# A change to a kernel

A Trainium2 kernel in raw Bass. Each change is traced through the code before it is run; then its result is given, and at the end why.

## The inputs

From the reference program:

~~~python
kernel_name = 'mk_seq_preln_d2_jaxref_r8_7bec94'
~~~

The reference program's inputs, by name, type and shape:

~~~text
L0_attn_hidden_states: float32 [2, 512, 256]
L0_attn_k_cache: float32 [2, 512, 16, 16]
L0_attn_v_cache: float32 [2, 512, 16, 16]
L0_attn_cos: float32 [2, 512, 16]
L0_attn_sin: float32 [2, 512, 16]
L0_attn_Wq: float32 [256, 256]
L0_attn_Wk: float32 [256, 256]
L0_attn_Wv: float32 [256, 256]
L0_attn_Wo: float32 [256, 256]
L0_attn_Wg: float32 [256, 256]
L0_attn_Wb: float32 [256, 16]
L0_attn_conv_wq: float32 [256, 4]
L0_attn_conv_wk: float32 [256, 4]
L0_attn_conv_wv: float32 [256, 4]
L0_attn_norm_w: float32 [16]
L0_ffn_gate_w: float32 [8, 256]
L0_ffn_expert_fc1: float32 [8, 176, 256]
L0_ffn_expert_fc2: float32 [8, 176, 256]
L0_ffn_expert_proj: float32 [8, 256, 176]
L0_ffn_shared_fc1: float32 [704, 256]
L0_ffn_shared_fc2: float32 [704, 256]
L0_ffn_shared_proj: float32 [256, 704]
L0_ffn_shared_gate_w: float32 [1, 256]
L1_attn_Wqkv: float32 [256, 2560]
L1_attn_Wo: float32 [2048, 256]
L1_ffn_gate_w: float32 [16, 256]
L1_ffn_w_gate: float32 [16, 176, 256]
L1_ffn_w_up: float32 [16, 176, 256]
L1_ffn_w_down: float32 [16, 256, 176]
~~~

## The kernel

This version passes the check below. Parts that the changes do not touch are left out, as marked.

~~~python
from contextlib import ExitStack
import numpy as np
import concourse.bass as bass
from concourse import mybir
P = 128
BATCH, SEQ, DIM = 2, 512, 256
TOK = BATCH * SEQ
NT = TOK // P
KD = DIM // P
HALF = TOK // 2
EPS = 1e-5
H0, D0, CONV = 16, 16, 4
# ... lines 13 to 23 left out
MOE = [(8, 2, 176, 704), (16, 6, 176, 0)]
MOE_TILES = [-(-(e * f + s) // P) for e, k, f, s in MOE]
MOE_GATES = [e + (1 if s else 0) for e, k, f, s in MOE]
PIECES = 3
SHARED = MOE[0][0] * MOE[0][2] // P
CAP = TOK
NB = (TOK * MOE[0][1] + MOE[0][0] * (P - 1)) // P
WE = 2 * KD * MOE[0][2] + 2 * DIM
# ... lines 32 to 37 left out
AX = mybir.AxisListType
class Signal:
    def __init__(self, sem):
        self.sem, self.n = sem, 0
    def by(self, instruction, k=1):
        self.n += k
        return instruction.then_inc(self.sem, k)
def build(nc, io):
    ctx = ExitStack()
    with ctx:
        def sb(name, shape, dt=F32):
            return ctx.enter_context(nc.sbuf_tensor(name, shape, dt))
        def sem(name):
# ... lines 51 to 57 stand in the diff
        headmask = sb("headmask", [P, P])
        stats = sb("stats", [P, NT, 6])
        mv = sb("mv", [P, NT, 2])
        std = sb("std", [P, NT])
        rstd = sb("rstd", [P, NT])
        eps_ln = sb("eps_ln", [P, 1])
        warm = sb("warm", [P, 10])
        rw = [sb(f"rw{s}", [P, KD, MOE_GATES[s]]) for s in range(2)]
        tri = [sb(f"tri{s}", [P, MOE[s][0] ** 2]) for s in range(2)]
        w0 = sb("w0", [P, 5, KD, DIM])
        wo0 = sb("wo0", [P, KD, DIM])
        conv_w = sb("conv_w", [P, 3, KD, CONV])
        norm_w = sb("norm_w", [P, 1])
        arena = sb("arena", [P, ARENA])
# ... lines 72 to 79 left out
        consts = [(wo0, "wo0"), (norm_w, "norm_w"), (causal_t, "causal_t"), (tri[0], "tri0"), (rw[0], "rw0"),
                  (tri[1], "tri1"), (rw[1], "rw1")]
        n_const = 16 * len(consts)
        ln_st, ln_mv, ln_rs = (Signal(sem(f"ln_{n}")) for n in ("st", "mv", "rs"))
        ln_std, ln_xn, ln_tp, ln_xT = (sem(f"ln_{n}") for n in ("std", "xn", "tp", "xT"))
        class Norm:
            def dve(self, dve, arrived):
                for half in range(2):
                    tiles = range(half * 4, half * 4 + 4)
                    for n in tiles:
                        if n % 2 == 0:
                            dve.wait_ge(arrived[n // 2].sem, 16)
                        ln_st.by(nc.vector.bn_stats(stats[:, n, :], x_sb[:, n, :]))
                    for n in tiles:
                        dve.wait_ge(ln_st.sem, n + 1)
                        ln_mv.by(nc.vector.bn_aggr(mv[:, n, :], stats[:, n, :]))
                    tiles = slice(half * 4, half * 4 + 4)
                    dve.wait_ge(ln_std, half + 1)
                    ln_rs.by(nc.vector.reciprocal(rstd[:, tiles], std[:, tiles]))
                    dve.wait_ge(ln_rs.sem, half + 1)
                    for n in range(half * 4, half * 4 + 4):
                        nc.vector.tensor_scalar(xn[:, n, :], x_sb[:, n, :], mv[:, n, 0:1], rstd[:, n:n + 1],
                                                ALU.subtract, ALU.mult).then_inc(ln_xn, 1)
            def act_std(self, act, half):
                tiles = slice(half * 4, half * 4 + 4)
                act.wait_ge(ln_mv.sem, 4 * half + 4)
                nc.scalar.activation(std[:, tiles], mv[:, tiles, 1], ACT.Sqrt, bias=eps_ln[:]).then_inc(ln_std, 1)
            def act_turn(self, act, half):
                for k in range(KD):
                    q = half * KD + k
                    act.wait_ge(ln_tp, q + 1)
                    nc.scalar.copy(xnT[:, k, half * HALF:(half + 1) * HALF], bank[q][:]).then_inc(ln_xT, 1)
            def pe_turn(self, pe, half):
                pe.wait_ge(ln_xn, 4 * (half + 1))
                for k in range(KD):
                    q = half * KD + k
                    for j in range(4):
                        mm = nc.tensor.transpose(bank[q][:, j * P:(j + 1) * P],
                                                 xn[:, half * 4 + j, k * P:(k + 1) * P], ident[:])
# ... lines 119 to 125 stand in the diff
            warm=warm, xnT=xnT, xn=xn, ident=ident, headmask=headmask, w0=w0, wo0=wo0, conv_w=conv_w, norm_w=norm_w,
            x_sb=x_sb, s_xres=s_xres, s_wk=s_wk, s_wr=s_wr, s_cst=s_cst, n_cst=32, s_id=s_id, s_const=s_const,
            n_const=n_const, ln_xT=ln_xT, ln_xn=ln_xn, norm=norm))
        block = ctx.enter_context(nc.Block())
        @block.sync
        def _(sp):
            for j in range(2):
                sp.dma_start(x_sb[:, 2 * j:2 * j + 2, :], io["x"][:, 2 * j:2 * j + 2, :]).then_inc(s_x[j].sem, 16)
            sp.dma_start(ident[:], io["ident"]).then_inc(s_id.sem, 16)
            for j in range(2, 4):
                sp.dma_start(x_sb[:, 2 * j:2 * j + 2, :], io["x"][:, 2 * j:2 * j + 2, :]).then_inc(s_x[j].sem, 16)
            sp.dma_start(w0[:, 0:2], io["w0"][:, 0:2]).then_inc(s_wk.sem, 16)
# ... lines 138 to 140 left out
            sp.dma_start(w0[:, 2:5], io["w0"][:, 2:5]).then_inc(s_wr.sem, 16)
# ... lines 142 to 146 left out
        def _(pool):
            pool.memset(eps_ln[:], EPS).then_inc(s_eps, 1)
# ... lines 149 to 167 left out
        def _(dve):
            norm.dve(dve, s_x)
            attn0.dve(dve)
# ... lines 171 to 178 stand in the diff
    def at(off, n):
        assert off + n <= ARENA
        return arena[:, off:off + n]
# ... lines 182 to 184 left out
    cb = at(4096, 1536).rearrange("p (r n) -> p r n", r=3)
# ... lines 186 to 190 left out
    qr, rt, ru, on, oT = (at(16912 + SEQ * i, SEQ) for i in range(5))
# ... lines 192 to 194 left out
    wo = at(22560, 2 * DIM).rearrange("p (r n) -> p r n", r=2)
    NW = 5
    w_gu = at(35204, NW * 2 * KD * P).rearrange("p (r n) -> p r n", r=NW)
    w_dn = at(35204 + NW * 512, NW * DIM).rearrange("p (r n) -> p r n", r=NW)
    cwT = w0[:].rearrange("p t k n -> p (t k n)")[:, 0:1024].rearrange("p (r n) -> p r n", r=2)
# ... lines 200 to 206 stand in the diff
    bhT = at(16384, 512).rearrange("p (r j n) -> p r j n", r=2, j=2)
    yo = at(16896, 768).rearrange("p (r n) -> p r n", r=3)
    xg1 = at(26624, NT * DIM).rearrange("p (n d) -> p n d", n=NT)
# ... lines 210 to 219 stand in the diff
            for name, n in (("mk", 64), ("mks", 16), ("pos", 64), ("gp", 64), ("tk", 64), ("sf", 8), ("gf", 16), ("wk", 16),
                            ("nb", E), ("cb", E), ("ce", E), ("dl", E), ("over", E * E), ("prod", E * E),
                            ("ge", NB * E), ("ej", NB), ("cs", NB), ("row", NB)):
                names[name] = at(base, n)
                base += n
            v4 = lambda a: a.rearrange("p (r t e) -> p r t e", r=2, e=E)
            self.mk, self.pos, self.gp, self.tk = (v4(names[n]) for n in ("mk", "pos", "gp", "tk"))
            self.mks = names["mks"].rearrange("p (r e) -> p r e", r=2)
            self.sf = names["sf"].rearrange("p (k t) -> p k t", k=2)
            self.gf = names["gf"].rearrange("p (r k t) -> p r k t", r=2, k=2)
            self.wk = names["wk"].rearrange("p (r k t) -> p r k t", r=2, k=2)
            self.nb, self.cb, self.ce, self.dl = (names[n] for n in ("nb", "cb", "ce", "dl"))
            self.over, self.prod = (names[n].rearrange("p (i j) -> p i j", i=E) for n in ("over", "prod"))
            self.ge = names["ge"].rearrange("p (b e) -> p b e", e=E)
            self.ej, self.cs, self.row = (names[n] for n in ("ej", "cs", "row"))
    dp = Dispatch(4736)
    class Scratch:
        def __init__(self, s, base):
            E, NE = MOE[s][0], MOE_GATES[s]
            sizes = [4 * E, 4 * E, 12, 4 * NE, 4 * E * E, 4 * E * E]
            offs = [base + sum(sizes[:i]) for i in range(len(sizes))]
            lg, ex, sm, cw, gt, eq = (at(o, n) for o, n in zip(offs, sizes))
            v3 = lambda a, n: a.rearrange("p (t e) -> p t e", e=n)
            self.lg, self.ex, self.cw, self.sm = v3(lg, E), v3(ex, E), v3(cw, NE), sm.rearrange("p (a t) -> p a t", a=3)
            self.gt, self.eq = (a.rearrange("p (t i j) -> p t i j", t=4, i=E) for a in (gt, eq))
            self.gtf, self.eqf = gt, eq
    scr = [Scratch(0, 5472), Scratch(0, 4096), Scratch(1, 24000)]
    scr.append(scr[2])
# ... lines 248 to 267 left out
    def cuts_of(s, i):
        E, _, F, _ = MOE[s]
# ... lines 270 to 272 left out
    NBL = [16 * ((NB - j + 2) // 3) for j in range(3)]
# ... lines 274 to 293 left out
    order = ["k0", "q0"]
# ... lines 295 to 304 left out
    s_cb = [sem(f"moe_cb{j}") for j in range(3)]
    s_lg, s_sub, s_cw, s_ct, s_cwT = (sem(f"moe_{n}") for n in ("lg", "sub", "cw", "ct", "cwT"))
    s_r, s_exp = Signal(sem("moe_r")), Signal(sem("moe_exp"))
    s_pg, s_pu, s_silu, s_mu, s_h, s_pd = (sem(f"moe_{n}") for n in ("pg", "pu", "silu", "mu", "h", "pd"))
    s_cs, s_one, s_k, s_v, s_ve, s_q, s_rot, s_qr = (sem(f"a1_{n}") for n in ("cs", "one", "k", "v", "ve", "q", "rot", "qr"))
# ... lines 310 to 315 left out
    s_pl, s_pf, s_tab, s_zf, s_rows, s_we = (sem(f"ds_{n}") for n in ("pl", "pf", "tab", "zf", "rows", "we"))
    MK, PS, SX = (1, 4), (2, 5), (3, 6)
# ... lines 318 to 325 stand in the diff
    class Rest:
        def ln_stats(self, dve, e):
            sl = 2 * (e % 4)
            dve.wait_ge(s_xres.sem, LN_RES[e])
            for i, n in enumerate(LN[e]):
                ln_st.by(nc.vector.bn_stats(stats[:, sl + i, :], x_sb[:, n, :]))
            dve.wait_ge(ln_st.sem, ln_st.n)
            for i in range(2):
                ln_mv.by(nc.vector.bn_aggr(mv[:, sl + i, :], stats[:, sl + i, :]))
        def ln_std(self, act, e):
            sl = 2 * (e % 4)
            act.wait_ge(ln_mv.sem, NT + 2 * e + 2)
            nc.scalar.activation(std[:, sl:sl + 2], mv[:, sl:sl + 2, 1], ACT.Sqrt, bias=eps_ln[:]).then_inc(ln_std, 1)
        def ln_norm(self, dve, e):
            sl = 2 * (e % 4)
            dve.wait_ge(ln_std, 2 + e + 1)
            ln_rs.by(nc.vector.reciprocal(rstd[:, sl:sl + 2], std[:, sl:sl + 2]))
# ... lines 343 to 345 left out
            for i, n in enumerate(LN[e]):
                nc.vector.tensor_scalar(xn[:, n, :], x_sb[:, n, :], mv[:, sl + i, 0:1], rstd[:, sl + i:sl + i + 1],
                                        ALU.subtract, ALU.mult).then_inc(ln_xn, 1)
        def ln_turn(self, pe, e):
            pe.wait_ge(ln_xn, NT + 2 * e + 2)
            for k in range(KD):
                for i, n in enumerate(LN[e]):
                    mm = nc.tensor.transpose(LN_BANK[e][:, (2 * k + i) * P:(2 * k + i + 1) * P],
                                             xn[:, n, k * P:(k + 1) * P], ident[:])
            mm.then_inc(ln_tp, 1)
        def ln_evac(self, act, e):
            act.wait_ge(ln_tp, 4 + e + 1)
            if e < 4:
                v6 = xnT[:].rearrange("p k (g b u x) -> p k g b u x", g=2, b=BATCH, u=2)
# ... lines 360 to 375 left out
        def step(self, dve, ins):
            s_r.by(ins)
            dve.wait_ge(s_r.sem, s_r.n)
        def route_a(self, dve, r):
# ... lines 380 to 384 left out
            nc.vector.tensor_tensor(c.lg[:], ps, c.sm[:, 0, :].unsqueeze(2).to_broadcast([P, 4, E]),
                                    ALU.subtract).then_inc(s_sub, 1)
# ... lines 387 to 394 left out
        def route_b1(self, dve, r):
            s = RT[r][0]
            E, c, step = MOE[s][0], scr[r], self.step
# ... lines 398 to 405 left out
        def route_b2(self, dve, r):
            s = RT[r][0]
            E, c, step = MOE[s][0], scr[r], self.step
# ... lines 409 to 411 left out
        def route_b3(self, dve, r):
            s = RT[r][0]
            E, K, c, step = MOE[s][0], MOE[s][1], scr[r], self.step
            step(dve, nc.vector.tensor_reduce(c.lg[:], c.gt[:], AX.X, ALU.add))
            if s == 0:
                step(dve, nc.vector.tensor_scalar(dp.mk[:, r, :, :], c.lg[:], float(K), None, ALU.is_lt))
                nc.vector.tensor_reduce(dp.mks[:, r, :], dp.mk[:, r, :, :].rearrange("p t e -> p e t"), AX.X,
                                        ALU.add).then_inc(s_pl, 1)
# ... lines 420 to 436 left out
        def places(self, pe, r):
            bk, E, o = bank[7], MOE[0][0], 32 * r
            pe.wait_ge(s_one, 4)
# ... lines 440 to 444 left out
            mm = nc.tensor.matmul(bk[:, o:o + 32], causal_t[:], dp.mk[:, r, :, :].rearrange("p t e -> p (t e)"),
                                  start=True, stop=False, skip_group_check=True)
            for l in range(3):
                mm = nc.tensor.matmul(bk[:, o + E * (l + 1):o + 32].rearrange("p (t e) -> p t e", e=E), ones[:],
                                      dp.mk[:, r, l:l + 1, :].to_broadcast([P, 3 - l, E]),
                                      start=False, stop=(r == 0 and l == 2), skip_group_check=True)
            if r == 1:
                mm = nc.tensor.matmul(bk[:, o:o + 32].rearrange("p (t e) -> p t e", e=E), ones[:],
                                      dp.mks[:, 0:1, :].to_broadcast([P, 4, E]), start=False, stop=True, skip_group_check=True)
                for q in range(2):
                    mm = nc.tensor.matmul(bk[:, 64:64 + E], ones[:], dp.mks[:, q, :], start=(q == 0), stop=(q == 1),
                                          skip_group_check=True)
            mm.then_inc(s_pf, 1)
        def place_read(self, dve, r):
            dve.wait_ge(s_pf, r + 1)
            ps = bank[7][:, 32 * r:32 * r + 32].rearrange("p (t e) -> p t e", e=8)
            nc.vector.tensor_tensor(dp.pos[:, r, :, :], ps, c_base[:].unsqueeze(1).to_broadcast([P, 4, 8]),
                                    ALU.add).then_inc(s_pl, 1)
        def place_rows(self, dve, r):
            c, step = scr[r], self.step
            dve.wait_ge(s_pl, PS[r])
            for k in range(2):
                ins = nc.vector.scalar_tensor_tensor(out=dp.tk[:, k, :, :], in0=c.lg[:], scalar=float(k), in1=dp.pos[:, r, :, :],
                                                     op0=ALU.is_equal, op1=ALU.mult)
# ... lines 469 to 474 stand in the diff
                                                     op0=ALU.is_equal, op1=ALU.mult)
                s_r.by(ins)
            dve.wait_ge(s_r.sem, s_r.n)
            step(dve, nc.vector.tensor_reduce(dp.wk[:, r, :, :], dp.tk, AX.X, ALU.add))
        def block_table(self, dve):
            E, step = MOE[0][0], self.step
            bc = lambda a: a.unsqueeze(1).to_broadcast([P, E, E])
            step(dve, nc.vector.tensor_tensor(dp.over, bank[7][:, 64:64 + E].unsqueeze(2).to_broadcast([P, E, E]), bc(c_edge[:]),
                                              ALU.is_gt))
            step(dve, nc.vector.tensor_reduce(dp.nb, dp.over, AX.X, ALU.add))
            step(dve, nc.vector.tensor_tensor(dp.prod, tri[0][:].rearrange("p (i j) -> p i j", i=E), bc(dp.nb), ALU.mult))
            step(dve, nc.vector.tensor_reduce(dp.cb, dp.prod, AX.X, ALU.add))
            step(dve, nc.vector.tensor_tensor(dp.ce, dp.cb, dp.nb, ALU.add))
            row = c_row[:].unsqueeze(2).to_broadcast([P, NB, E])
            step(dve, nc.vector.tensor_tensor(dp.ge, row, dp.ce.unsqueeze(1).to_broadcast([P, NB, E]), ALU.is_ge))
            step(dve, nc.vector.tensor_reduce(dp.ej, dp.ge, AX.X, ALU.add))
            step(dve, nc.vector.tensor_tensor(dp.ge, dp.ge, dp.nb.unsqueeze(1).to_broadcast([P, NB, E]), ALU.mult))
            step(dve, nc.vector.tensor_reduce(dp.cs, dp.ge, AX.X, ALU.add))
            step(dve, nc.vector.scalar_tensor_tensor(out=dp.row, in0=dp.ej, scalar=float(CAP // P), in1=dp.cs,
                                                     op0=ALU.mult, op1=ALU.subtract))
# ... lines 495 to 514 stand in the diff
                pe.wait_ge(s_sy, 1)
            else:
                pe.wait_ge(s_bxe, j)
            for k in range(KD):
                mm = nc.tensor.transpose(b_x[:, k * P:(k + 1) * P], xg[:, j % 3, k * P:(k + 1) * P], ident[:])
            mm.then_inc(s_bx, 1)
        def block_gate_up(self, pe, j, off):
# ... lines 522 to 529 left out
            w = w_all[:, bass.ds(off, 2 * KD * FE)].rearrange("p (y k n) -> p k y n", y=2, k=KD)
# ... lines 531 to 534 left out
        def block_hidden(self, pe, j):
# ... lines 536 to 540 left out
            for q in range(2):
                mm = nc.tensor.transpose(b_h[0:HB, q * P:(q + 1) * P], bh[:, j % 2, q * HB:(q + 1) * HB], ident[:])
            mm.then_inc(s_bt, 1)
        def block_down(self, pe, j, off):
# ... lines 545 to 547 left out
            else:
                pe.wait_ge(s_bye, j)
            w = w_all[0:HB, 2 * KD * FE:][:, bass.ds(off, 2 * DIM)].rearrange("p (q n) -> p q n", q=2)
            for q in range(2):
                mm = nc.tensor.matmul(b_yb[:, 0:DIM], bhT[0:HB, j % 2, q, :], w[:, q, :], start=(q == 0), stop=(q == 1))
            mm.then_inc(s_bd, 1)
        def block_x(self, act, j):
# ... lines 555 to 557 left out
            nc.scalar.copy(xgT[:, j % 2, :, :], b_x[:, 0:DIM].rearrange("p (k n) -> p k n", k=KD)).then_inc(s_bxe, 1)
# ... lines 559 to 561 left out
                act.wait_ge(s_bm, j - 1)
            nc.scalar.activation(bs[:, j % 2, :], b_gu[j % 2][:, 0:FE], ACT.Silu).then_inc(s_bsi, 1)
# ... lines 564 to 574 stand in the diff
            if j >= 2:
                dve.wait_ge(s_bt, j - 1)
            nc.vector.tensor_tensor(bh[:, j % 2, :], bs[:, j % 2, :], b_gu[j % 2][:, FE:2 * FE], ALU.mult).then_inc(s_bm, 1)
# ... lines 578 to 582 left out
        def add_shared(self, dve, half, b):
            for l in (0, 1) if b == 0 else (2, 3):
                n = b * 4 + 2 * half + l % 2
                ins = nc.vector.scalar_tensor_tensor(out=x_sb[:, n, :], in0=Y[0][half][l // 2][:, (l % 2) * DIM:(l % 2 + 1) * DIM],
# ... lines 587 to 593 stand in the diff
                    b, half, u = n // 4, n // 2 % 2, n % 2
                    src = (xn, xg1)[k]
                    ins = nc.vector.scalar_tensor_tensor(out=x_sb[:, n, :], in0=src[:, n, :],
                                                         scalar=dp.wk[:, half, k, 2 * b + u:2 * b + u + 1], in1=x_sb[:, n, :],
                                                         op0=ALU.mult, op1=ALU.add)
                    if k == 0:
                        s_cx.by(ins)
                if k == 0:
                    dve.wait_ge(s_cx.sem, s_cx.n)
            s_xres.by(ins)
# ... lines 604 to 615 left out
        def load_cb(self, sp, M):
# ... lines 617 to 620 left out
            for a, b, e in pieces[M]:
                src = cw_dram[2 * s + half, e:e + 1, c0:c0 + n].to_broadcast([b - a, n])
                sp.dma_start(cb[a:b, M % 3, 0:n], src).then_inc(s_cb[M % 3], 16)
# ... lines 624 to 627 left out
        def sp(self, sp, attn0):
            sp.wait_ge(attn0.s_ft, 8)
            for L in range(NW):
# ... lines 631 to 639 stand in the diff
                for a, b, e in cuts_of(0, i):
                    o = e * WE + i * P + a - e * FE
                    dst = w_all[:, e * WE:e * WE + 2 * KD * FE].rearrange("p (q n) -> p q n", n=FE)
                    sp.dma_start(dst[:, :, i * P + a - e * FE:i * P + b - e * FE],
                                 io["w_gu0"][i].rearrange("p (q n) -> p q n", n=P)[:, :, a:b]).then_inc(s_we, 16)
            back = io["w_dn0"].rearrange("i p d -> (i p) d")
            for e in range(MOE[0][0]):
                dst = w_all[0:HB, e * WE + 2 * KD * FE:(e + 1) * WE].rearrange("p (q d) -> p q d", q=2)
                sp.dma_start(dst, back[e * FE:(e + 1) * FE, :].rearrange("(q p) d -> p q d", p=HB)).then_inc(s_we, 16)
# ... lines 649 to 656 left out
                self.load_dn(sp, L)
            sp.wait_ge(s_rows, SC)
            sp.wait_ge(s_tab, 2)
# ... lines 660 to 665 stand in the diff
                    for L in range(F0B, F0B + NW - 1):
                        self.load_gu(sp, L)
                        self.load_dn(sp, L)
                if j == 5:
# ... lines 670 to 675 stand in the diff
                    sp.dma_start(wq[:, n % 2], io["wq1"][(n + 2) % HQ]).then_inc(s_wq[n % 2], 16)
                if 1 <= n < NH - 1:
                    sp.wait_ge(s_y, n)
# ... lines 679 to 684 left out
            for M in range(F1, F1END):
# ... lines 686 to 693 left out
                if M == F1H1 + 4:
                    sp.wait_ge(s_xres.sem, 14)
                    sp.dma_start(io["out"][:, 0:4, :], x_sb[:, 0:4, :]).then_inc(s_out, 16)
            for q in range(2):
                sp.wait_ge(s_xres.sem, 15 + q)
                sp.dma_start(io["out"][:, 4 + 2 * q:6 + 2 * q, :], x_sb[:, 4 + 2 * q:6 + 2 * q, :]).then_inc(s_out, 16)
            sp.wait_ge(s_out, 48)
        def pool(self, pool):
            pool.wait_ge(s_const.sem, n_const)
            pool.memset(ones[:], 1.0).then_inc(s_one, 1)
            nc.gpsimd.iota(c_base[:], [[CAP, 8]], base=-1, channel_multiplier=0,
                           allow_small_or_imprecise_dtypes=True).then_inc(s_one, 1)
            nc.gpsimd.iota(c_edge[:], [[P, 8]], base=0, channel_multiplier=0,
# ... lines 707 to 712 stand in the diff
                pool.wait_ge(ln_xn, NT + 4 * r + 4)
# ... lines 714 to 729 stand in the diff
                for o, gap in ((0, 512), (P_OFF[3], P)):
                    blocks = pr[:, o:o + 2 * gap].rearrange("p (a n) -> p a n", a=2)[:, :, 0:P]
                    nc.gpsimd.tensor_tensor(blocks, blocks, causal_t[:].unsqueeze(1).to_broadcast([P, 2, P]),
# ... lines 733 to 738 left out
        def gate(self, pe, M, attn0):
# ... lines 740 to 753 left out
            elif M == F0B + 1:
                pe.wait_ge(s_bm, NB - 1)
            elif M == F0B + 2:
                pe.wait_ge(s_bm, NB)
            elif M == F0B + 3:
                pe.wait_ge(s_bye, NB)
# ... lines 760 to 763 left out
            for k in range(KD):
                mm = nc.tensor.matmul(ring(M)[0][:, 0:n], w_gu[:, slot_of(M), k * P:(k + 1) * P], xnT[:, k, cols],
# ... lines 766 to 783 left out
        def down(self, pe, M, attn0):
# ... lines 785 to 788 left out
            elif M == F0H1:
                pe.wait_ge(s_tab, 2)
# ... lines 791 to 845 left out
        def pe(self, pe, attn0):
# ... lines 847 to 867 left out
            pe.wait_ge(s_tab, 2)
# ... lines 869 to 876 left out
            for j in range(NB):
                if j + 2 < NB:
                    self.block_turn(pe, j + 2)
                if j + 1 < NB:
                    self.block_gate_up(pe, j + 1, off[j + 1])
                if j + 3 < NB:
# ... lines 883 to 887 left out
            self.block_down(pe, NB - 1, off[NB - 1])
# ... lines 889 to 903 left out
            self.values(pe, 0, b_s[0])
            pe.wait_ge(s_rot, rots("k0"))
# ... lines 906 to 912 stand in the diff
                if n in (4, 5):
                    self.ln_turn(pe, 2 + n)
# ... lines 915 to 1005 left out
        def act(self, act, attn0):
# ... lines 1007 to 1019 left out
            self.block_x(act, 0)
            self.block_silu(act, 0)
            self.block_x(act, 1)
# ... lines 1023 to 1038 stand in the diff
                    self.ready(ACT.Sqrt)
                    self.ln_std(act, 4)
                if M == F0END - 3:
# ... lines 1042 to 1091 left out
        def mul(self, dve, M):
# ... lines 1093 to 1102 left out
            dve.wait_ge(s_cb[M % 3], cb_n[M])
            dve.wait_ge(s_pd, M - 2)
            nc.vector.tensor_tensor(hh[:, M % 3, 0:n], tt[:, M % 2, 0:n], cb[:, M % 3, 0:n], ALU.mult).then_inc(s_h, 1)
        def residual(self, dve, n, src):
            xv = x_sb[:, n:n + 2, :].rearrange("p t c -> p (t c)")
            s_xres.by(nc.vector.tensor_tensor(xv, xv, src[:], ALU.add))
        def rotate(self, dve, name, src, dst):
# ... lines 1110 to 1116 left out
            nc.vector.tensor_tensor(dst, rt, ru, ALU.add).then_inc(s_qr, 1)
# ... lines 1118 to 1123 left out
        def dve(self, dve, attn0):
# ... lines 1125 to 1129 left out
            for M in range(F0B):
# ... lines 1131 to 1135 left out
                if M == 0:
                    self.ln_norm(dve, 2)
                    self.route_b2(dve, 0)
# ... lines 1139 to 1145 stand in the diff
                    self.route_b1(dve, 1)
                    self.route_b2(dve, 1)
                    self.route_b3(dve, 1)
                if M == 3:
# ... lines 1150 to 1156 stand in the diff
                    self.add_shared(dve, 0, 1)
            self.block_mul(dve, 0)
            for j in range(NB):
                if j + 1 < NB:
# ... lines 1161 to 1265 left out
def make_attn0(nc, io, sem, sb, arena, bank, rest, g):
    xnT, xn, ident, headmask, w0, wo0, conv_w, norm_w = (
        g[n] for n in ("xnT", "xn", "ident", "headmask", "w0", "wo0", "conv_w", "norm_w"))
    x_sb, s_xres, s_wk, s_wr, s_cst, s_const, n_const, ln_xT = (
        g[n] for n in ("x_sb", "s_xres", "s_wk", "s_wr", "s_cst", "s_const", "n_const", "ln_xT"))
    def at(off, n):
        assert off + n <= ARENA
        return arena[:, off:off + n]
# ... lines 1274 to 1297 left out
    gate = xn
# ... lines 1299 to 1380 left out
    s_one = sem("a0_one")
# ... lines 1382 to 1426 left out
    class Attn0:
# ... lines 1428 to 1437 left out
        def pe(self, pe):
# ... lines 1439 to 1519 left out
            nc.tensor.transpose(bank[3][:, 0:P], wn[:], ident[:]).then_inc(s_wt, 1)
# ... lines 1521 to 1545 left out
            pe.wait_ge(s_one, 1)
# ... lines 1547 to 1681 left out
        def fin_out(self, pe, t, batches=(0, 1)):
            if 0 in batches:
                pe.wait_ge(s_fte, t + 1)
                pe.wait_ge(s_one, 1 + KD)
# ... lines 1686 to 1691 left out
        def act(self, act):
# ... lines 1693 to 1771 left out
                    nc.scalar.activation(sq[1][:, u // 3, :], qn_[:, u // 3, :], ACT.Square).then_inc(s_sqq, 1)
            act.wait_ge(s_w, 3)
# ... lines 1774 to 1780 stand in the diff
                act.wait_ge(s_ft, i + 1)
                nc.scalar.copy(ftc[:, :, y, r0:r0 + n].rearrange("p u r -> p r u"),
                               b_ft[i % 3][:, 0:n * P].rearrange("p (r u) -> p r u", r=n)).then_inc(s_fta, 1)
            for a in range(KD):
                for u in range(2):
                    ins = nc.scalar.copy(qc[:, a, :].rearrange("p (n v u x) -> p n v u x", n=NT, v=2, u=2)[:, :, :, u, :],
                                         qn_[:, a, :].rearrange("p (n u v x) -> p n u v x", n=NT, v=2, u=2)[:, :, u, :, :])
# ... lines 1788 to 1827 left out
            act.wait_ge(s_one, 1)
# ... lines 1829 to 1879 left out
        def pool(self, pool):
# ... lines 1881 to 1886 left out
            nc.gpsimd.tensor_copy(place[:, :, 0:D0], ident[:].rearrange("p (h d) -> p h d", d=D0)).then_inc(s_one, 1)
# ... lines 1888 to 1911 left out
            for k in range(KD):
                nc.gpsimd.tensor_scalar(wo0[:, k, :], wo0[:, k, :], norm_w[:, 0:1], 1.0, ALU.mult, ALU.mult).then_inc(s_one, 1)
# ... lines 1914 to 1956 left out
            def finish_y(t):
# ... lines 1958 to 1960 left out
                nc.gpsimd.tensor_tensor(fsq.rearrange("p (n d) -> p n d", d=D0), ov,
                                        fst[2].unsqueeze(2).to_broadcast([P, 32, D0]), ALU.mult).then_inc(s_fy, 1)
# ... lines 1963 to 1966 left out
            def scale_v(t):
                pool.wait_ge(s_siv, KD + 4)
                for b in range(BATCH):
                    n = b * 4 + t
                    ins = nc.gpsimd.tensor_tensor(rt[:, n, :, D0:32], rt[:, n, :, D0:32],
# ... lines 1972 to 1984 left out
        def dve(self, dve):
            def taps(q):
                t, a, b = PROJ[q]
                sig, base = (s_cv, 3 * q) if q < 8 else (s_cvv, 3 * (q - 8))
                dst = (kpre, qpre, vc)[t][:, a, b * SEQ:(b + 1) * SEQ]
                dve.wait_ge(s_pe, q + 1)
                for tap in range(CONV - 1):
                    back = CONV - 1 - tap
                    if tap:
                        dve.wait_ge(sig, base + tap)
                    nc.vector.scalar_tensor_tensor(out=dst[:, back:], in0=proj_bank(q)[:, 0:SEQ - back],
                                                   scalar=conv_w[:, t, a, tap:tap + 1], in1=dst[:, back:],
                                                   op0=ALU.mult, op1=ALU.add).then_inc(sig, 1)
            dve.wait_ge(s_cst.sem, g["n_cst"])
            par = headmask[:].rearrange("p (q s x) -> p s q x", s=2, x=D0)[:, :, :, 0]
            nc.vector.tensor_reduce(evod[:], par, AX.X, ALU.add).then_inc(s_w, 1)
# ... lines 2001 to 2031 left out
            nc.vector.tensor_scalar(qn[:], bank[3][:, 0:P], eps_l2c, None, ALU.add).then_inc(s_w, 1)
# ... lines 2033 to 2057 left out
            for m in range(CH + 2):
# ... lines 2059 to 2081 left out
                if i < CH - 1:
                    dve.wait_ge(s_el, el_t[m] - (1 if z >= 1 else 0) - 0 - (0 if z >= 1 else 1))
                    dst = ful[0][:, i + 1:CH, :, 0:w]
                    nc.vector.tensor_tensor(dst, dst, tt, ALU.subtract).then_inc(s_el, 1)
                if z >= 1:
                    dve.wait_ge(s_el, el_z[z] - 1 - (1 if i < CH - 1 else 0))
                    dst = ful[1][:, z:CH, :, 0:z]
                    nc.vector.tensor_tensor(dst, dst, tz, ALU.add).then_inc(s_el, 1)
            dve.wait_ge(s_siv, KD + 4)
            dve.wait_ge(s_srk, 2)
            for n in (0, 4):
                nc.vector.tensor_tensor(rt[:, n, :, D0:32], rt[:, n, :, D0:32],
                                        wz[:, n * H0:(n + 1) * H0].unsqueeze(2).to_broadcast([P, H0, D0]), ALU.mult).then_inc(s_el, 1)
# ... lines 2095 to 2112 left out
            def xye(i):
# ... lines 2114 to 2118 left out
                for v in range(2):
                    o = n * P + v * 64
                    ins = nc.vector.tensor_tensor(xy_to(i, 1, v), xy_from(i, 1)[:, :, v, :, :],
# ... lines 2122 to 2127 left out
            nc.vector.tensor_scalar(qn[:], bank[6][:, 0:P], eps_l2c, 16e-5, ALU.add, ALU.mult).then_inc(s_w, 1)
# ... lines 2129 to 2175 left out
        def fin_ss(self, dve, t):
            dve.wait_ge(s_fsq, t + 1)
            nc.vector.tensor_reduce(fst[2], fsq.rearrange("p (n d) -> p n d", d=D0), AX.X, ALU.add).then_inc(s_fss, 1)
            dve.wait_ge(s_fss, 2 * t + 1)
            nc.vector.scalar_tensor_tensor(out=fst[0].rearrange("p (b h) -> p b h", b=2),
                                           in0=fst[2].rearrange("p (b h) -> p b h", b=2), scalar=1.0 / D0,
                                           in1=qn[:].rearrange("p (b t h) -> p b t h", b=2, t=4)[:, :, t, :],
                                           op0=ALU.mult, op1=ALU.add).then_inc(s_fss, 1)
# ... lines 2184 to 2191 left out
def layouts(inp):
# ... lines 2193 to 2200 left out
    gate = {0: np.concatenate([f("L0_ffn_expert_fc1").reshape(-1, DIM), f("L0_ffn_shared_fc1")]),
            1: f("L1_ffn_w_gate").reshape(-1, DIM)}
    up = {0: np.concatenate([f("L0_ffn_expert_fc2").reshape(-1, DIM), f("L0_ffn_shared_fc2")]),
          1: f("L1_ffn_w_up").reshape(-1, DIM)}
# ... lines 2205 to 2207 left out
    for s in range(2):
        if f"ffn{s}" not in STAGES:
            continue
        E, K, F, S = MOE[s]
# ... lines 2212 to 2224 left out
    same = p[:, None] // D0 == p[None, :] // D0
# ... lines 2226 to 2249 left out
def kernel(**inputs):
# ... lines 2251 to 2254 left out
    io = {n: nc.dram_tensor(f"in_{n}", a.shape, mybir.dt.from_np(a.dtype), kind="ExternalInput").ap()
          for n, a in arrays.items()}
    io["out"] = nc.dram_tensor("out_x", (P, NT, DIM), F32, kind="ExternalOutput").ap()
# ... lines 2258 to 2261 left out
~~~

## The check

Each version is built for the chip and then run in the instruction-level simulator with its race detector on. The run must end, and the outputs must be finite and agree with the reference within bounds. A version can fail by a data race, a semaphore race, a deadlock, NaN or inf, wrong values, a read of memory that it has not written, or a refusal by the build. The simulator fills memory that was never written with NaN and refuses most reads of bytes that still belong to an earlier tile.

## Change 1, to the kernel above

~~~diff
--- before.py
+++ after.py
@@ -51,7 +51,8 @@
             return ctx.enter_context(nc.semaphore(name))
         bank = [ctx.enter_context(nc.psum_tensor(f"bank{i}", [P, 512], F32)) for i in range(8)]
         x_sb = sb("x_sb", [P, NT, DIM])
-        xn = sb("xn", [P, NT, DIM])
+        xnw = sb("xn", [P, NT, DIM + 2])
+        xn = xnw[:, :, 0:DIM]
         xnT = sb("xnT", [P, KD, TOK])
         ident = sb("ident", [P, P])
         causal_t = sb("causal_t", [P, P])
@@ -119,7 +120,7 @@
                     mm.then_inc(ln_tp, 1)
         norm = Norm()
         rest = make_rest(nc, io, sem, sb, arena, bank, dict(
-            x_sb=x_sb, xn=xn, xnT=xnT, ident=ident, causal_t=causal_t, stats=stats, mv=mv, std=std, rstd=rstd,
+            x_sb=x_sb, xn=xn, xnw=xnw, xnT=xnT, ident=ident, causal_t=causal_t, stats=stats, mv=mv, std=std, rstd=rstd,
             eps_ln=eps_ln, warm=warm, rw=rw, tri=tri, w0=w0, s_xres=s_xres, s_const=s_const, n_const=n_const,
             ln_st=ln_st, ln_mv=ln_mv, ln_rs=ln_rs, ln_std=ln_std, ln_xn=ln_xn, ln_tp=ln_tp, ln_xT=ln_xT))
         attn0 = make_attn0(nc, io, sem, sb, arena, bank, rest, dict(
@@ -171,8 +172,8 @@
             rest.dve(dve, attn0)
 def make_rest(nc, io, sem, sb, arena, bank, g):
     warm, spare = g["warm"], iter(range(2, 10))
-    x_sb, xn, xnT, ident, causal_t, stats, mv, std, rstd, eps_ln, rw, tri, w0 = (
-        g[n] for n in ("x_sb", "xn", "xnT", "ident", "causal_t", "stats", "mv", "std", "rstd", "eps_ln", "rw", "tri", "w0"))
+    x_sb, xn, xnw, xnT, ident, causal_t, stats, mv, std, rstd, eps_ln, rw, tri, w0 = (
+        g[n] for n in ("x_sb", "xn", "xnw", "xnT", "ident", "causal_t", "stats", "mv", "std", "rstd", "eps_ln", "rw", "tri", "w0"))
     s_xres, s_const, n_const = g["s_xres"], g["s_const"], g["n_const"]
     ln_st, ln_mv, ln_rs, ln_std, ln_xn, ln_tp, ln_xT = (
         g[n] for n in ("ln_st", "ln_mv", "ln_rs", "ln_std", "ln_xn", "ln_tp", "ln_xT"))
@@ -200,7 +201,7 @@
     rc = sb("rc", [P, KT])
     FE, HB = MOE[0][2], MOE[0][2] // 2
     w_all = at(23296, MOE[0][0] * WE)
-    xg = at(14352, 768).rearrange("p (r n) -> p r n", r=3)
+    xg = at(17664, 3 * (DIM + 2)).rearrange("p (r n) -> p r n", r=3)
     xgT = at(15120, 512).rearrange("p (r k n) -> p r k n", r=2, k=KD)
     bs = at(15632, 2 * FE).rearrange("p (r n) -> p r n", r=2)
     bh = at(15632 + 2 * FE, 2 * FE).rearrange("p (r n) -> p r n", r=2)
@@ -210,10 +211,11 @@
     ones = sb("ones", [P, P])
     c_base, c_edge, c_row = sb("c_base", [P, 8]), sb("c_edge", [P, 8]), sb("c_row", [P, NB])
     sidx = sb("sidx", [P, 2, 2, 4], mybir.dt.int32)
-    gidx = sb("gidx", [P, 2, 2, 4], mybir.dt.int32)
+    ridx = sb("ridx", [P, NB], mybir.dt.int32)
+    row_a, row_b, c_lane, c_exp = sb("row_a", [P, NB]), sb("row_b", [P, NB]), sb("c_lane", [P, 1]), sb("c_exp", [P, 8])
     tab = sb("tab", [P, 2, NB], mybir.dt.int32)
-    rows_in = nc.dram_tensor("rows_in", ((MOE[0][0] * CAP // P + 1) * P, DIM), F32, kind="Internal").ap()
-    rows_out = nc.dram_tensor("rows_out", (NB * P, DIM), F32, kind="Internal").ap()
+    rows_in = nc.dram_tensor("rows_in", ((MOE[0][0] * CAP // P + 1) * P, DIM + 2), F32, kind="Internal").ap()
+    rows_out = nc.dram_tensor("rows_out", (P + 2 * NT * P, DIM), F32, kind="Internal").ap()
     class Dispatch:
         def __init__(self, base):
             E, names = MOE[0][0], {}
@@ -318,8 +320,8 @@
     ZF, SC = 16 * 5, 16 * 16
     n_we = 16 * (sum(len(cuts_of(0, i)) for i in range(SHARED)) + MOE[0][0])
     s_sy, s_cx = sem("ds_sy"), Signal(sem("ds_cx"))
-    s_ga = [sem(f"ds_ga{e}") for e in range(3)]
-    s_st = [sem(f"bl_st{j}") for j in range(3)]
+    s_ro = [sem(f"bl_ro{j}") for j in range(3)]
+    s_ld, s_ix = [sem(f"ds_ld{e}") for e in range(2)], sem("bl_ix")
     s_bx, s_bxe, s_bg, s_bsi, s_bm, s_bt, s_bte, s_bd, s_bye = (
         sem(f"bl_{n}") for n in ("x", "xe", "g", "si", "m", "t", "te", "d", "ye"))
     cw_dram = nc.dram_tensor("cw_rows", (4, 16, HALF), F32, kind="Internal").ap()
@@ -469,6 +471,11 @@
                 s_r.by(ins)
             dve.wait_ge(s_r.sem, s_r.n)
             step(dve, nc.vector.tensor_reduce(dp.sf, dp.tk, AX.X, ALU.add))
+            step(dve, nc.vector.scalar_tensor_tensor(out=dp.gp[:, r, :, :], in0=c.lg[:], scalar=1.0,
+                                                     in1=c_exp[:].unsqueeze(1).to_broadcast([P, 4, 8]), op0=ALU.is_equal, op1=ALU.mult))
+            for b in range(2):
+                step(dve, nc.vector.tensor_reduce(xnw[:, 4 * b + 2 * r:4 * b + 2 * r + 2, DIM + 1], dp.gp[:, r, 2 * b:2 * b + 2, :],
+                                                  AX.X, ALU.add))
             nc.vector.tensor_copy(sidx[:, r, :, :], dp.sf).then_inc(s_pl, 1)
             for k in range(2):
                 ins = nc.vector.scalar_tensor_tensor(out=dp.tk[:, k, :, :], in0=c.lg[:], scalar=float(k), in1=c.ex[:],
@@ -495,20 +502,6 @@
             step(dve, nc.vector.tensor_tensor(dp.row, dp.row, c_row[:], ALU.add))
             nc.vector.tensor_scalar(tab[:, 0, :], dp.row, float(E * CAP // P), float(P), ALU.min, ALU.mult).then_inc(s_tab, 1)
             nc.vector.tensor_scalar(tab[:, 1, :], dp.ej, float(E - 1), float(WE), ALU.min, ALU.mult).then_inc(s_tab, 1)
-        def place_back(self, dve):
-            E, step = MOE[0][0], self.step
-            step(dve, nc.vector.scalar_tensor_tensor(out=dp.dl, in0=dp.cb, scalar=float(P), in1=c_base[:],
-                                                     op0=ALU.mult, op1=ALU.subtract))
-            v = lambda a: a.rearrange("p r t e -> p (r t) e")
-            step(dve, nc.vector.tensor_tensor(v(dp.gp), v(dp.pos), dp.dl.unsqueeze(1).to_broadcast([P, 8, E]), ALU.add))
-            for r in range(2):
-                for k in range(2):
-                    ins = nc.vector.scalar_tensor_tensor(out=dp.tk[:, k, :, :], in0=scr[r].lg[:], scalar=float(k),
-                                                         in1=dp.gp[:, r, :, :], op0=ALU.is_equal, op1=ALU.mult)
-                    s_r.by(ins)
-                dve.wait_ge(s_r.sem, s_r.n)
-                step(dve, nc.vector.tensor_reduce(dp.gf[:, r, :, :], dp.tk, AX.X, ALU.add))
-            nc.vector.tensor_scalar(gidx[:], dp.gf, 1.0, None, ALU.subtract).then_inc(s_tab, 1)
         def block_turn(self, pe, j):
             pe.wait_ge(s_cb[j % 3], 16 * (j // 3 + 1))
             if j == 0:
@@ -564,11 +557,8 @@
         def block_y(self, act, j):
             act.wait_ge(s_bd, j + 1)
             if j >= 3:
-                act.wait_ge(s_st[j % 3], 16 * (j // 3))
+                act.wait_ge(s_ro[j % 3], 16 * (j // 3))
             nc.scalar.copy(yo[:, j % 3, :], b_yb[:, 0:DIM]).then_inc(s_bye, 1)
-        def block_store(self, act, j):
-            act.wait_ge(s_bye, j + 1)
-            act.dma_start(rows_out[j * P:(j + 1) * P, :], yo[:, j % 3, :]).then_inc(s_st[j % 3], 16)
         def block_mul(self, dve, j):
             dve.wait_ge(s_bsi, j + 1)
             dve.wait_ge(s_bg, j + 1)
@@ -587,7 +577,7 @@
                                                      scalar=scr[half].cw[:, l, 8:9], in1=x_sb[:, n, :], op0=ALU.mult, op1=ALU.add)
             ins.then_inc(s_sy, 1)
         def add_rows(self, dve, q):
-            dve.wait_ge(s_ga[min(q, 2)], 128 if q >= 2 else 64)
+            dve.wait_ge(s_ld[q // 2], 32)
             dve.wait_ge(s_sy, 4 if q == 3 else 3 if q == 1 else 2)
             for k in range(2):
                 for n in (2 * q, 2 * q + 1):
@@ -631,9 +621,10 @@
                 self.load_gu(sp, L)
                 self.load_dn(sp, L)
             sp.wait_ge(attn0.s_sz, 3)
-            zeros = attn0.zeros.unsqueeze(1).to_broadcast([P, 13, DIM])
+            flat = rows_in.rearrange("(p a) d -> p (a d)", p=P)
+            zeros = attn0.zeros[:, 0:129].unsqueeze(1).to_broadcast([P, 26, 129])
             for q in range(5):
-                sp.dma_start(rows_in.rearrange("(a p) d -> p a d", p=P)[:, 13 * q:13 * q + 13, :], zeros).then_inc(s_zf, 16)
+                sp.dma_start(flat[:, 26 * 129 * q:26 * 129 * (q + 1)].rearrange("p (a d) -> p a d", a=26), zeros).then_inc(s_zf, 16)
             sp.wait_ge(attn0.s_xyd, 16)
             sp.wait_ge(attn0.s_xy, 16)
             for i in range(SHARED):
@@ -660,6 +651,7 @@
             for j in range(NB):
                 if j >= 3:
                     sp.wait_ge(s_bx, j - 2)
+                    sp.wait_ge(s_ix, 4 * j - 10)
                 row = sp.value_load(tab[0:1, 0, j:j + 1], min_val=0, max_val=MOE[0][0] * CAP)
                 sp.dma_start(xg[:, j % 3, :], rows_in[bass.ds(row, P), :]).then_inc(s_cb[j % 3], 16)
                 if j == 2:
@@ -670,6 +662,12 @@
                     for L in range(F0B + NW - 1, NL0):
                         self.load_gu(sp, L)
                         self.load_dn(sp, L)
+            for j in range(3):
+                sp.wait_ge(s_ro[j], NBL[j])
+            back = rows_out[P:, :].rearrange("(k n p) d -> k p n d", k=2, p=P)
+            for q in range(2):
+                for k in range(2):
+                    sp.dma_start((xn, xg1)[k][:, 4 * q:4 * q + 4, :], back[k][:, 4 * q:4 * q + 4, :]).then_inc(s_ld[q], 16)
             for n in range(NH):
                 if n < NH - 2:
                     sp.wait_ge(s_q, n + 1)
@@ -707,6 +705,13 @@
                            allow_small_or_imprecise_dtypes=True).then_inc(s_one, 1)
             nc.gpsimd.iota(c_row[:], [[1, NB]], base=0, channel_multiplier=0,
                            allow_small_or_imprecise_dtypes=True).then_inc(s_one, 1)
+            nc.gpsimd.iota(c_lane[:], [[0, 1]], base=0, channel_multiplier=1,
+                           allow_small_or_imprecise_dtypes=True).then_inc(s_one, 1)
+            nc.gpsimd.iota(xnw[:, :, DIM], [[P, NT]], base=P, channel_multiplier=1,
+                           allow_small_or_imprecise_dtypes=True).then_inc(s_one, 1)
+            nc.gpsimd.iota(c_exp[:], [[1, 8]], base=1, channel_multiplier=0,
+                           allow_small_or_imprecise_dtypes=True).then_inc(s_one, 1)
+            pool.wait_ge(s_one, 7)
             pool.wait_ge(s_zf, ZF)
             for r in range(2):
                 pool.wait_ge(s_pl, SX[r])
@@ -714,16 +719,26 @@
                 for l in range(4):
                     for k in range(2):
                         nc.gpsimd.indirect_dma_start(rows_in, bass.IndirectOffsetOnAxis(ap=sidx[:, r, k, l:l + 1], axis=0),
-                                                     xn[:, l // 2 * 4 + 2 * r + l % 2, :], None).then_inc(s_rows, 16)
-            pool.wait_ge(s_tab, 3)
-            for j in range(3):
-                pool.wait_ge(s_st[j], NBL[j])
-            for n in range(NT):
-                b, r, u = n // 4, n // 2 % 2, n % 2
-                for k in range(2):
-                    nc.gpsimd.indirect_dma_start((xn, xg1)[k][:, n, :], None, rows_out,
-                                                 bass.IndirectOffsetOnAxis(ap=gidx[:, r, k, 2 * b + u:2 * b + u + 1], axis=0)
-                                                 ).then_inc(s_ga[min(n // 2, 2)], 16)
+                                                     xnw[:, l // 2 * 4 + 2 * r + l % 2, :], None).then_inc(s_rows, 16)
+            pool.wait_ge(s_tab, 2)
+            for j in range(NB + 2):
+                if j < NB:
+                    pool.wait_ge(s_cb[j % 3], 16 * (j // 3 + 1))
+                    nc.gpsimd.tensor_scalar(row_a[:, j:j + 1], xg[:, j % 3, DIM:DIM + 1], c_lane[:], 0.0,
+                                            ALU.max, ALU.add).then_inc(s_ix, 1)
+                    nc.gpsimd.tensor_scalar(row_b[:, j:j + 1], xg[:, j % 3, DIM + 1:DIM + 2], dp.ej[:, j:j + 1], 1.0,
+                                            ALU.subtract, ALU.is_equal).then_inc(s_ix, 1)
+                    pool.wait_ge(s_ix, 4 * j + 2)
+                    nc.gpsimd.tensor_scalar(row_b[:, j:j + 1], row_b[:, j:j + 1], float(NT * P), row_a[:, j:j + 1],
+                                            ALU.mult, ALU.add).then_inc(s_ix, 1)
+                    pool.wait_ge(s_ix, 4 * j + 3)
+                    nc.gpsimd.tensor_copy(ridx[:, j:j + 1], row_b[:, j:j + 1]).then_inc(s_ix, 1)
+                if j >= 2:
+                    i = j - 2
+                    pool.wait_ge(s_ix, 4 * i + 4)
+                    pool.wait_ge(s_bye, i + 1)
+                    nc.gpsimd.indirect_dma_start(rows_out, bass.IndirectOffsetOnAxis(ap=ridx[:, i:i + 1], axis=0),
+                                                 yo[:, i % 3, :], None).then_inc(s_ro[i % 3], 16)
             pool.memset(v[:, :, :, DH:DH + 1], 1.0).then_inc(s_one, 1)
             for n in range(NH):
                 pool.wait_ge(s_ex, n + 1)
@@ -906,7 +921,7 @@
             self.queries(pe, 0)
             pe.wait_ge(s_sy, 4)
             self.keys(pe, 1, b_y[0])
-            pe.wait_ge(s_one, 5)
+            pe.wait_ge(s_one, 8)
             for n in range(NH):
                 grp = n // REP
                 pe.wait_ge(s_rot, rots(f"q{n}"))
@@ -1023,16 +1038,12 @@
             for j in range(NB):
                 if j + 2 < NB:
                     self.block_x(act, j + 2)
-                if j >= 2:
-                    self.block_store(act, j - 2)
                 if j + 1 < NB:
                     self.block_silu(act, j + 1)
                 if j:
                     self.block_y(act, j - 1)
             self.silu(act, F0B)
-            self.block_store(act, NB - 2)
             self.block_y(act, NB - 1)
-            self.block_store(act, NB - 1)
             for M in range(F0B + 1, F0END):
                 self.silu(act, M)
                 if M == F0END - 4:
@@ -1139,7 +1150,7 @@
                 if M == 1:
                     self.route_b3(dve, 0)
                 if M == 2:
-                    dve.wait_ge(s_one, 4)
+                    dve.wait_ge(s_one, 7)
                     self.place_read(dve, 0)
                     self.place_rows(dve, 0)
                     self.route_a(dve, 1)
@@ -1150,7 +1161,6 @@
                     self.place_read(dve, 1)
                     self.place_rows(dve, 1)
                     self.block_table(dve)
-                    self.place_back(dve)
                 if M == T0:
                     dve.wait_ge(s_pd, T0)
                     self.add_shared(dve, 0, 0)
@@ -1774,7 +1784,7 @@
             nc.scalar.activation(kn[:], rkn[:], ACT.Sqrt).then_inc(s_srk, 1)
             def gates(i):
                 act.wait_ge(s_g, i + 1)
-                nc.scalar.activation(gate[:, 2 * i:2 * i + 2, :].rearrange("p n c -> p (n c)"), bank[i % 2][:],
+                nc.scalar.activation(gate[:, 2 * i:2 * i + 2, :], bank[i % 2][:].rearrange("p (n c) -> p n c", n=2),
                                      ACT.Sigmoid).then_inc(s_ge, 1)
             def ft_out(i):
                 y, r0, n = i % 2, i // 2 * 4, 2 if i == 7 else 4
~~~

### Trace

**Step 1. Hunks in order.**
- `xnw` is [P, 8, 258]; `xn` becomes its 0:256 view, and `xnw` is passed to `make_rest`.
- `xg` moves to arena 17664 with row width 258.
- `gidx` goes; `ridx`, `row_a`, `row_b`, `c_lane`, `c_exp` arrive. `rows_in` is 258 wide; `rows_out` has 128 + 2048 rows.
- `s_ga`, `s_st` go; `s_ro[3]`, `s_ld[2]`, `s_ix` arrive.
- `place_rows` writes `dp.gp` and column 257 of `xnw`. `place_back` and its third `s_tab` increment go.
- `block_y` waits on `s_ro`; `block_store` goes; `add_rows` waits on `s_ld`.
- SP: reshaped zero fill, an `s_ix` wait, `s_ro` waits, four plain loads into `xn`/`xg1`.
- Pool: three iotas (`s_one` to 7), the scatter from `xnw`, a block loop computing `ridx` and scattering `yo`. PE waits 8, DVE waits 7.
- `gates` writes a 3-D view.

**Step 2. Zero fill.** `rows_in` has (8·1024/128+1)·128 = 8320 rows. Per partition of `flat`: 65·258 = 16770 floats. The loop covers 5·26·129 = 16770. Columns 256 and 257 are therefore zeroed too, and Pool still has `wait_ge(s_zf, ZF)` before scattering.

**Step 3. Who writes columns 256 and 257 of `xnw` before the first scatter?** The iota puts 128 + 128n + p in column 256; Pool waits `s_one` 7: ones 1, base 2, edge 3, row 4, lane 5, column 6, exp 7. Column 257 is written for tiles 4b+2r and 4b+2r+1, each reduce followed by its `s_r` wait, then `sidx` raises `s_pl`. `SX = (3, 6)` matches the third increment: mks 1, pos 2, sidx 3. The scatter's tile `l//2*4+2r+l%2` agrees. DVE reads `c_exp` after its wait for 7. The v memset makes 8, which PE awaits.

**Step 4. Index arithmetic.** A real row gives `row_a` = max(128 + token, lane) = 128 + token. `row_b` tests (e+1) − ej == 1 for the rank-1 copy; a rank-0 copy carries the expert of rank 1, which differs, so it gives 0. Rank 1 adds 1024. The largest row is 128+1023+1024 = 2175, the last of 2176. A zero row gives max(0, lane) = lane, and 0 − ej is never 1. So every padding row of lane p goes to `rows_out[p]`, inside one DMA without duplicates.

**Step 5. Read-back.** `back` takes row 128 + 1024k + 128n + p into tile n. Every token has both copies, so all 2048 rows are written before the read. `NBL` for NB = 3064//128 = 23 is 128, 128, 112; slots hold 8, 8, 7 blocks. `s_ld[q]` gets 32, and `add_rows(q)` waits for `s_ld[q // 2]` at 32. These agree.

**Step 6. Can SP overwrite `xg` under Pool?** For j=3 SP waits `s_bx` 1 and `s_ix` 2; block 0's two readers make 1 and 2. For j=12: 38 = 4·9+2. For j=22: 78 = 4·19+2. Pool's wait on `s_cb[j%3]` at 16·(j//3+1) sees one load in flight per slot. The slots are protected.

**Step 7. Pool chain.** Instruction 3 reads `row_a`, `row_b` after `s_ix` 4j+2; the copy waits 4j+3; the scatter waits 4i+4 (i=0: 4; i=20: 84; i=22: 92). Each follows the producer's completion, as the Trainium skill's page on the GPSIMD engine requires across cores. `dp.ej` is complete before `s_tab` 2. It occupies 5392..5414, inside the `cb` range whose layer-1 loads come after SP's blocks. A tensor operand in SBUF with pointer scalars has no PSUM operand.

**Step 8. Deadlock?** `block_y(j-1)` needs scatter j−4, issued in Pool trip j−2, which needs `xg` block j−2, whose load needs the transpose of block j−5. Those lie behind it. At j=22, Y 21 needs scatter 18, trip 20, load 20, turn 17. No cycle appears in the printed lines.

**Step 9. Arena.** `xg` covers 17664..18437; `yo` ends at 17664. It overlaps `rt` (17424..17935) and `ru` (17936..18447), used by layer-1 rotation, which needs values after `add_rows`, hence after all `s_ro`. Earlier attn0 occupants and the place of `v` are in left-out lines. `xg1` overlaps `w_all`, but SP loads it after all blocks are scattered. The removed `block_store` waits are replaced by Pool's `wait_ge(s_bye, i + 1)` and `block_y`'s `s_ro` wait: `yo` slot 0 for j=3 needs 16.

**Step 10. Are two block scatters ordered where they write the same row?** Scatter i waits `s_ix` and `s_bye` i+1. Y(i) waits only for scatter i−3. So i, i+1 and i+2 may all be in flight, on three different semaphores. The Trainium skill's page on DMA says that two DMAs through the same engine and queue are not ordered in their writes; only the completion semaphore orders them.

Do they share rows? By step 4, each padding lane p writes `rows_out[p]`. The 2048 routed rows fill 16 blocks plus at most 7 more for rounding; full use of 23 would require extreme remainders. With 20 used blocks, blocks 20, 21 and 22 are wholly padding, so all write rows 0..127. Scatter 21 waits `s_bye` 22, which implies scatter 18 only, not 20. The overlap is real and unordered.

**Step 11. Consequence.** Rows 0..127 are never read (`rows_out[P:]`), so values stay right whichever write lands. The old stores went to distinct `j * P` ranges, and the `rows_in` scatters hit distinct rows, so neither had this overlap. How the detector judges data-driven destinations cannot be read from the code.

**Step 12. Remaining places.** The `gates` output and input both have shape [P, 2, 256]. Other attn0 uses of `xn` are partly left out. Space grows by a few hundred bytes; the total cannot be formed.

**Step 13. Weighing.** Values, counts and slot protection close. The one fault is the write-write overlap in the dump rows between neighbouring Pool scatters, nearly certain for the trailing blocks. The forecast is a data race, with real doubt whether the detector resolves indirect rows.

Verdict before the run: it fails with a data race (chance of passing: 48 in 100).

### Result

The version failed with a data race.

~~~text
RaceCondition: Single-core race (core 0)
WRITE(rows_out) without proper synchronization with prior op WRITE(rows_out) that updates bl_ro2 to 16, but this WRITE only waited on bl_ro2 >= 0. Both are SDMA packets (numbered per (queue, engine) ring, over the whole run, in the order their producers registered them): prior is packet #18 on SWDGE queue 0 (qPoolDynamic) engine 15; current is packet #20 on SWDGE queue 0 (qPoolDynamic) engine 15: same ring (engine 15), but no packet from #18 up to (not including) #20 carries DMB or WB, and a bit on the later packet itself orders nothing before it. Remedy: DMB or WB on the earlier packet (or on [cut]
Prior Instruction I-1306 :  PL DMACopy out=[dt.float32@rows_out_set:[[256, 2176], [1, 256]]] in=[dt.float32@arena_set+17408:[[39300, 128], [1, 256]], dt.int32@ridx_set+2:[[23, 128], [1, 1]], R[Pool_last_index_1304]] queue=qPoolDynamic mode=Copy oob_is_err=True cce_op=AluOpType.bypass single_packet=False ant_dge_precooked=False  update:S[bl_ro2]+=16
Current Instruction I-1330 :  PL DMACopy out=[dt.float32@rows_out_set:[[256, 2176], [1, 256]]] in=[dt.float32@arena_set+17152:[[39300, 128], [1, 256]], dt.int32@ridx_set+4:[[23, 128], [1, 1]], R[Pool_last_index_1328]] queue=qPoolDynamic mode=Copy oob_is_err=True cce_op=AluOpType.bypass single_packet=False ant_dge_precooked=False  update:S[bl_ro1]+=16
~~~

## Trying a fix

Step 10 found this. Prior I-1306 is block 2 (`ridx`+2, `yo` at 17408, `bl_ro2`); current I-1330 is block 4 (`ridx`+4, 17152, `bl_ro1`). Both put padding into rows 0..127. The remedy is cut off. Blocks that may be in flight together need separate dump rows.

~~~diff
--- before.py
+++ after.py
@@ -213,8 +213,8 @@
     sidx = sb("sidx", [P, 2, 2, 4], mybir.dt.int32)
     ridx = sb("ridx", [P, NB], mybir.dt.int32)
-    row_a, row_b, c_lane, c_exp = sb("row_a", [P, NB]), sb("row_b", [P, NB]), sb("c_lane", [P, 1]), sb("c_exp", [P, 8])
+    row_a, row_b, c_lane, c_exp = sb("row_a", [P, NB]), sb("row_b", [P, NB]), sb("c_lane", [P, 3]), sb("c_exp", [P, 8])
     tab = sb("tab", [P, 2, NB], mybir.dt.int32)
     rows_in = nc.dram_tensor("rows_in", ((MOE[0][0] * CAP // P + 1) * P, DIM + 2), F32, kind="Internal").ap()
-    rows_out = nc.dram_tensor("rows_out", (P + 2 * NT * P, DIM), F32, kind="Internal").ap()
+    rows_out = nc.dram_tensor("rows_out", (3 * P + 2 * NT * P, DIM), F32, kind="Internal").ap()
     class Dispatch:
         def __init__(self, base):
@@ -665,5 +665,5 @@
             for j in range(3):
                 sp.wait_ge(s_ro[j], NBL[j])
-            back = rows_out[P:, :].rearrange("(k n p) d -> k p n d", k=2, p=P)
+            back = rows_out[3 * P:, :].rearrange("(k n p) d -> k p n d", k=2, p=P)
             for q in range(2):
                 for k in range(2):
@@ -706,7 +706,7 @@
             nc.gpsimd.iota(c_row[:], [[1, NB]], base=0, channel_multiplier=0,
                            allow_small_or_imprecise_dtypes=True).then_inc(s_one, 1)
-            nc.gpsimd.iota(c_lane[:], [[0, 1]], base=0, channel_multiplier=1,
+            nc.gpsimd.iota(c_lane[:], [[P, 3]], base=0, channel_multiplier=1,
                            allow_small_or_imprecise_dtypes=True).then_inc(s_one, 1)
-            nc.gpsimd.iota(xnw[:, :, DIM], [[P, NT]], base=P, channel_multiplier=1,
+            nc.gpsimd.iota(xnw[:, :, DIM], [[P, NT]], base=3 * P, channel_multiplier=1,
                            allow_small_or_imprecise_dtypes=True).then_inc(s_one, 1)
             nc.gpsimd.iota(c_exp[:], [[1, 8]], base=1, channel_multiplier=0,
@@ -725,5 +725,5 @@
                 if j < NB:
                     pool.wait_ge(s_cb[j % 3], 16 * (j // 3 + 1))
-                    nc.gpsimd.tensor_scalar(row_a[:, j:j + 1], xg[:, j % 3, DIM:DIM + 1], c_lane[:], 0.0,
+                    nc.gpsimd.tensor_scalar(row_a[:, j:j + 1], xg[:, j % 3, DIM:DIM + 1], c_lane[:, j % 3:j % 3 + 1], 0.0,
                                             ALU.max, ALU.add).then_inc(s_ix, 1)
                     nc.gpsimd.tensor_scalar(row_b[:, j:j + 1], xg[:, j % 3, DIM + 1:DIM + 2], dp.ej[:, j:j + 1], 1.0,
~~~

Padding of block j now goes to rows 128·(j%3) + lane. Block j-3 reuses those rows, but `block_y` waits for its `s_ro` count before `s_bye` releases scatter j. Routed rows start at 384, above every dump row, and end at 2431 of 2432. SBUF grows by two floats per partition. The run had reached only block 4, so a fault in the read-back or in later arena reuse could still show. Chance of passing: 80 in 100.

The patched version passed the check.

The run confirms that the reported overlap is gone and that the read-back and later arena reuse raise nothing in the check; it was not run on a chip. The patch cures the fault: three blocks may still be in flight, and no wait is added. It gives up 256 more dump rows. "need separate dump rows" is too strong, since a wait for the earlier scatters' completion would also order them. No other printed place needs mending.

## Why change 1 failed

The Trainium skill's DMA page gives the rule: sharing a queue and engine does not order two writes, and a completion wait does. Before the change the stores went to distinct `j * P` ranges, so no order between blocks was needed. By the code a chip would not be harmed (not run): the contested rows 0..127 are skipped by `rows_out[P:]`, and the read-back waits for all of `s_ro`.

The trace in hindsight. The forecast before the run was right. Step 10 decided it, on step 4's arithmetic.

Step 10's "implies scatter 18 only" is false: `s_bye` at 22 also covers Y(20) and Y(19), hence scatters 17 and 16 and earlier; 19 and 20 stay open. Step 13's "between neighbouring Pool scatters" is too narrow: the reported pair is two blocks apart, a distance that step 10's "i, i+1 and i+2" had included. Its "nearly certain for the trailing blocks" is not refuted, since the message shows one pair. That pair is of partly filled early blocks: 2048 routed rows fill at least 16 blocks, so neither block 2 nor block 4 is wholly padding. The trace did not say that such blocks collide as well.

Step 11's doubt about data-driven destinations is settled as far as this pair was flagged. Steps 8, 9 and 12 rested partly on left-out lines; the patched version's pass showed no second fault there.

To carry over. When a scatter sends padding to dump rows, check whether two scatters that can be in flight together share a dump row, and list which earlier completion semaphores each one's waits really cover, even if those rows are never read.
